# A change to a kernel

A Trainium2 kernel in raw Bass. Each change is traced through the code before it is run; then its result is given, and at the end why.

## The inputs

From the reference program:

~~~python
kernel_name = 'mk_vit_tower_cls_d2_tok_img768_r4_572872'
~~~

The reference program's inputs, by name, type and shape:

~~~text
x: float32 [32, 3, 112, 112]
cls_tok: float32 [1, 1, 192]
L0_tok_W: float32 [192, 768]
L0_attn_V_w: float32 [16, 192]
L0_attn_U_w: float32 [192, 16]
L0_attn_E1_w: float32 [64, 192]
L0_attn_E1_b: float32 [64]
L0_attn_E2_w: float32 [3, 64]
L0_attn_E2_b: float32 [3]
L0_attn_a_base: float32 [192]
L0_attn_a_delta: float32 [192]
L0_attn_C_w: float32 [192, 192]
L0_attn_G_w: float32 [192, 192]
L0_attn_G_b: float32 [192]
L0_ffn_Wg: float32 [192, 8]
L0_ffn_W1: float32 [8, 192, 768]
L0_ffn_b1: float32 [8, 768]
L0_ffn_W2: float32 [8, 768, 192]
L0_ffn_b2: float32 [8, 192]
L1_attn_Wqr: float32 [192, 192]
L1_attn_Wqi: float32 [192, 192]
L1_attn_Wkr: float32 [192, 192]
L1_attn_Wki: float32 [192, 192]
L1_attn_Wv: float32 [192, 192]
L1_ffn_enc_w: float32 [192, 64]
L1_ffn_enc_b: float32 [64]
L1_ffn_sw_w: float32 [64, 8]
L1_ffn_sw_b: float32 [8]
L1_ffn_w1: float32 [8, 192, 64]
L1_ffn_b1: float32 [8, 64]
L1_ffn_w2: float32 [8, 64, 192]
L1_ffn_b2: float32 [8, 192]
~~~

## The kernel

This version passes the check below. Parts that the changes do not touch are left out, as marked.

~~~python
from contextlib import ExitStack
import concourse.bass as bass
from concourse import mybir
ALU = mybir.AluOpType
ACT = mybir.ActivationFunctionType
AX = mybir.AxisListType
F32 = mybir.dt.float32
I32 = mybir.dt.int32
P = 128
B, T, D = 32, 50, 192
FG = 96
HALF = 64
CB = 8
CT = CB * T
CW = CB * HALF
TILES = CB // 2
CHUNKS = B // CB
NT = B // 2
KC = 6
E = 8
# ... lines 21 to 24 left out
HEADS, DH = 12, 16
HG = 3
EPS = 1e-5
HW = 2 * T
# ... lines 29 to 31 left out
MOE_TILES = 2 * B * T // P + E - 1
TABLE = MOE_TILES + 4
# ... lines 34 to 39 stand in the diff
OFF = 1e18
def build(nc, A, out):
    with ExitStack() as ctx:
        here = [SBUF_START]
        def sb(name, shape, dt=F32):
            size = 4
            for n in shape[1:]:
                size *= n
            t = nc.alloc_sbuf_tensor_at(name, shape, dt, offset=here[0])
            here[0] += -(-size // 32) * 32
            return t
        def sem(name):
            return ctx.enter_context(nc.semaphore(name))
# ... lines 53 to 56 left out
        ps = ctx.enter_context(nc.psum_tensor("ps", [P, 8, 512], F32))
# ... lines 58 to 77 left out
        def two(name, shape, dt=F32):
            return [sb(f"{name}{u}", shape, dt) for u in range(2)]
        stats = two("stats", [P, TILES, 6])
        meanvar = two("meanvar", [P, TILES, 2])
        rstd = two("rstd", [P, TILES])
        x_tok = two("x_tok", [P, TILES, D])
        xT = two("xT", [FG + E, 2, CW])
        h = sb("h", [P, NT, D])
        ramp = sb("ramp", [P, TABLE])
# ... lines 87 to 91 left out
        row_index = sb("row_index", [P, 1])
        in_first = sb("in_first", [P, 1])
        in_second = sb("in_second", [P, 1])
        valid = sb("valid", [P, 1])
        skip = sb("skip", [P, 1])
        region = sb("region", [P, E])
# ... lines 98 to 102 left out
        best = two("best", [P, TILES])
        second_exp = two("second_exp", [P, TILES])
        rank = two("rank", [P, TILES, E])
        others = two("others", [P, TILES, E])
        chosen = two("chosen", [P, TILES + 1, E])
        row_of = two("row_of", [P, TILES, E])
        row_sum = two("row_sum", [P, 2, TILES])
# ... lines 110 to 120 stand in the diff
        n_tiles = sb("n_tiles", [P, E])
        ones_e = sb("ones_e", [P, E])
        tiles_to = sb("tiles_to", [P, E])
        tile_expert = sb("tile_expert", [P, TABLE])
        tiles_behind = sb("tiles_behind", [P, TABLE])
        live = sb("live", [P, TABLE])
        tile_row = sb("tile_row", [P, TABLE])
        load_row = sb("load_row", [P, TABLE])
# ... lines 129 to 135 stand in the diff
        zT = two("zT", [RE + 16, CW])
        gelu_e = two("gelu_e", [64, CT])
        lam = two("lam", [FG, 2, CW])
        sT = two("sT", [FG, 2, CW])
# ... lines 140 to 146 stand in the diff
        b1 = sb("b1", [P, E, HC])
        w2 = sb("w2", [P, E, HC * D])
# ... lines 149 to 151 left out
        behind = sb("behind", [P, TABLE, E - 1])
        here[0] = shared
        wq = sb("wq", [FG, 2, HG * P])
# ... lines 155 to 163 left out
        tiles_at = here[0]
        s_hidT = two("s_hidT", [P, 4, CW])
# ... lines 166 to 172 stand in the diff
        b1_act_now = two("b1_act_now", [P, HC // 2])
        b1_dve_now = two("b1_dve_now", [P, HC // 2])
        hidT = two("hidT", [P, HC, P])
        ys = two("ys", [P, D])
        here[0] = max(here[0], layer_two_at)
        q = two("q", [P, HG, CW])
        vals = two("vals", [P, CB, HEADS // 2, 2, VW])
# ... lines 180 to 183 left out
        y_first = two("y_first", [P, TILES, D])
        y_second = two("y_second", [P, TILES, D])
        squares = two("squares", [P, HEADS, 2, T])
        sc_max = two("sc_max", [P, TILES * HEADS])
        probsT = two("probsT", [P, HEADS // 2, P])
        inv_sum = two("inv_sum", [P, HEADS])
# ... lines 190 to 193 left out
        s_sum = two("s_sum", [P, TILES])
        s_prob = two("s_prob", [P, TILES])
# ... lines 196 to 203 stand in the diff
        embedded = sem("embedded")
        ident_zero = sem("ident_zero")
# ... lines 206 to 217 left out
        route_step = sem("route_step")
        second_done = sem("second_done")
        chosen_done = sem("chosen_done")
# ... lines 221 to 227 stand in the diff
        null_zero = sem("null_zero")
        tails_zero = sem("tails_zero")
# ... lines 230 to 239 left out
        xs_in = sem("xs_in")
# ... lines 241 to 243 left out
        w1_act_done = sem("w1_act_done")
        w1_dve_done = sem("w1_dve_done")
        hidT_act_done = sem("hidT_act_done")
# ... lines 247 to 253 stand in the diff
        moe_added = sem("moe_added")
# ... lines 255 to 317 left out
        h_done = sem("h_done")
# ... lines 319 to 325 stand in the diff
            return bass.AP(ap.tensor, ap.offset, [list(ap.ap[0]), [0, n], *map(list, ap.ap[1:])])
        def count(cc, u):
            return 2 * cc + u + 1
        def chunk_of(buf, cc, u):
            return buf[:, bass.ds((2 * cc + u) * TILES, TILES), :]
        def tile_of(buf, cc, u, i):
            return buf[:, bass.ds((2 * cc + u) * TILES + i, 1), :].rearrange("p i d -> p (i d)")
        def spread(ap, n):
            return bass.AP(ap.tensor, ap.offset, [*map(list, ap.ap), [0, n]])
# ... lines 335 to 355 left out
        def zero_tails(engine, experts):
            engine.wait_ge(next_rows_done, 1)
            for e in experts:
                row = engine.value_load(next_row_int[0:1, e:e + 1], min_val=0, max_val=NULL_ROW - P)
                engine.dma_start(xs_dram[bass.ds(row, P), :], zeros[:, :]).then_inc(
                    tails_zero if experts[0] == 0 else act_tails_zero, 16)
        with nc.Block() as block:
            @block.sync
            def _(sp):
                def load_patches(c):
                    sp.dma_start(patches[c % 2][:, :, :], A["patches"][c]).then_inc(patches_in[c % 2], 16)
                def load_expert(e):
                    sp.dma_start(w1_low[:, e, :], A["W1_low"][e]).then_inc(w_in, 16)
                    sp.dma_start(w1_high[:, e, :], A["W1_high"][e]).then_inc(w_in, 16)
# ... lines 370 to 377 stand in the diff
                                 A["patches"][0][:, :, 2 * P * half:2 * P * half + 2 * P]
                                 ).then_inc(patches_in[0] if half else first_patches_in, 16)
                sp.wait_ge(cls_zero, 1)
                for row in (0, HALF):
                    sp.dma_start(cls[row:row + 1, :], A["cls"]).then_inc(cls_in, 16)
                load_patches(1)
                for dst, src in loads:
                    sp.dma_start(dst, src).then_inc(load, 16)
# ... lines 386 to 388 left out
                for c in range(2, CHUNKS):
                    sp.wait_ge(patch_done, c - 1)
                    load_patches(c)
                for e in range(E // 2, E):
                    load_expert(e)
                sp.wait_ge(const_done, 1)
                sp.dma_start(xs_dram[NULL_ROW:NULL_ROW + P, :], zeros[:, :]).then_inc(null_zero, 16)
                sp.wait_ge(patch_done, CHUNKS)
                for dst, src in late_loads:
                    sp.dma_start(dst, src).then_inc(late_in, 16)
                sp.wait_ge(off_done, 1)
                for e in range(E):
                    sp.dma_start(s_w1[FG + e:FG + e + 1, 1, R1 * e:R1 * e + R1], A["s_b1"][e:e + 1, :]).then_inc(late_in, 16)
                zero_tails(sp, range(E // 2))
                sp.wait_ge(table_done, 1)
                loads_of = [sp.value_load(load_row_int[0:1, v:v + 1], min_val=0, max_val=ROWS - P) for v in range(2)]
                sp.wait_ge(null_zero, 16)
                sp.wait_ge(tails_zero, 16 * (E // 2))
                sp.wait_ge(act_tails_zero, 16 * (E // 2))
                for u in range(2):
                    sp.wait_ge(scattered[u], MOVES * PAIRS)
                for v in range(2):
# ... lines 411 to 430 stand in the diff
                        sp.dma_start(
                            out[CT * c:CT * c + CT, :].rearrange("(i two t) d -> two t i d", two=2, t=T)[half],
                            out_tok[c % 2][HALF * half:HALF * half + T, :, :]).then_inc(out_done, 16)
                sp.wait_ge(out_done, 32 * CHUNKS)
            @block.gpsimd
            def _(pool):
# ... lines 437 to 442 left out
                nc.gpsimd.iota(ramp_int[:, :], [[1, TABLE]], base=0, channel_multiplier=0).then_inc(ramp_done, 1)
# ... lines 444 to 465 left out
                def scatter(u, tiles):
                    for i in tiles:
                        for k in range(2):
                            nc.gpsimd.indirect_dma_start(
                                out=xs_dram[:, :], out_offset=bass.IndirectOffsetOnAxis(ap=rows[u][:, k, i:i + 1], axis=0),
                                in_=x2_tok[u][:, i, :], in_offset=None, bounds_check=ROWS - 1,
                                oob_is_err=False).then_inc(scattered[u], 16)
                for u in range(2):
                    inverse_deviation(0, u, count(0, u))
                for pair in range(PAIRS):
# ... lines 476 to 479 left out
                    pool.wait_ge(rows_done, count(pair, 0))
                    scatter(0, range(TILES - 1))
                    if pair < PAIRS - 1:
                        inverse_deviation(0, 1, count(pair + 1, 1))
                    scatter(0, range(TILES - 1, TILES))
                    pool.wait_ge(rows_done, count(pair, 1))
                    scatter(1, range(TILES))
                for u in range(2):
                    pool.wait_ge(scattered[u], MOVES * PAIRS)
                pool.wait_ge(table_done, 1)
                for u in range(2):
# ... lines 491 to 520 stand in the diff
            def _(pe):
                def turn(norm, u, banks, n):
                    pe.wait_ge(x_done[norm], n)
                    for g in range(2):
                        for i in range(TILES):
                            mm = pe.transpose(ps[0:FG, banks + g, P * i:P * i + P],
                                              (x2_tok if norm == 1 else x_tok)[u][:, i, FG * g:FG * g + FG],
                                              ident[:, :])
                        mm.then_inc(xT_in_psum[norm], 1)
                def group_there(norm, n, g):
                    pe.wait_ge(xT_done[norm], 2 * n - 1 + g)
                pe.wait_ge(first_load, 16)
                X = [0, 4]
                Y = [2, 6]
                def embed(pair, u, tiles=range(TILES)):
                    if pair or u:
                        pe.wait_ge(patches_in[u], 16 * pair + 16)
                    else:
                        pe.wait_ge(first_patches_in, 16)
                    if pair:
                        pe.wait_ge(tanh_g_done, count(pair - 1, u))
# ... lines 542 to 679 left out
                for cc in range(PAIRS):
# ... lines 681 to 716 left out
                    def scores(t):
                        u, i = divmod(t, TILES)
                        if t < 2:
                            pe.wait_ge(kk_act_done, 2 * count(cc, t))
# ... lines 721 to 728 stand in the diff
                                                   kk[u][32 * r:32 * r + 32, j, 2 * i + b, :, :],
                                                   start=True, stop=True)
                        mm.then_inc(scores_in_psum, 1)
                    normed(0)
                    queries_keys(0, range(HG))
# ... lines 734 to 741 left out
                    for t in range(2 * TILES + 1):
                        if t < 2 * TILES:
# ... lines 744 to 751 left out
                            for pr in range(HEADS // 2):
                                h0 = HEADS * i + 2 * pr
                                mm = pe.transpose(ps[:, W[t % 2] + pr // 3, P * (pr % 3):P * (pr % 3) + P],
                                                  sc[u][:, h0:h0 + 2, :].rearrange("p h k -> p (h k)"), ident[:, :])
                            mm.then_inc(pT_in_psum, 1)
                        if t >= 1:
                            u, i = divmod(t - 1, TILES)
                            slot = (t - 1) % 2
                            pe.wait_ge(pT_act_done, 8 * cc + t)
# ... lines 761 to 768 stand in the diff
                            mm.then_inc(ctx_in_psum, 1)
# ... lines 770 to 814 left out
            def _(act):
# ... lines 816 to 823 left out
                X = [0, 4]
                Y = [2, 6]
                for cc in range(PAIRS):
# ... lines 827 to 832 left out
                    for u in range(2):
                        act.wait_ge(bu_done, 2 * cc + u + 1)
                        for g in range(2):
                            last = nc.scalar.activation(seqs(lam[u][:, g, :]), packed(ps[0:FG, X[u] + g, 0:CT]),
# ... lines 837 to 839 left out
                        for g in range(2):
                            last = nc.scalar.activation(seqs(lam[u][:, g, :]), seqs(lam[u][:, g, :]),
# ... lines 842 to 871 left out
                with act.Fori(0, MOE_TILES // 2) as tt:
                    for v in range(2):
# ... lines 874 to 876 left out
                        for m in range(3):
                            last = nc.scalar.activation(hidT[v][:, m, :], ps[:, 4 + 2 * v, P * m:P * m + P],
# ... lines 879 to 886 left out
                for cc in range(PAIRS):
# ... lines 888 to 891 left out
                    def low_values(u):
                        act.wait_ge(v_in_psum, count(cc, u))
                        for bank in range(2):
                            last = nc.scalar.copy(
# ... lines 896 to 960 left out
            def _(dve):
                X = [0, 4]
                Y = [2, 6]
                nc.vector.memset(cls[:, :], 0.0).then_inc(cls_zero, 1)
                for u in range(2):
                    nc.vector.memset(lam[u][:, :, :], 0.0)
                    nc.vector.memset(zT[u][RE:RE + 16, :], 0.0)
# ... lines 968 to 974 stand in the diff
                nc.vector.tensor_copy(ramp[:, :], ramp_int[:, :]).then_inc(ramp_copied, 1)
                dve.wait_ge(ramp_copied, 1)
                nc.vector.tensor_scalar(in_first[:, :], row_index[:, :], float(T), None, ALU.is_lt)
                nc.vector.tensor_scalar(in_second[:, :], row_index[:, :], float(HALF), None, ALU.is_ge).then_inc(ramp_copied, 1)
                dve.wait_ge(ramp_copied, 2)
                nc.vector.scalar_tensor_tensor(in_second[:, :], row_index[:, :], float(HALF + T), in_second[:, :],
                                               ALU.is_lt, ALU.mult).then_inc(ramp_copied, 1)
                dve.wait_ge(ramp_copied, 3)
# ... lines 983 to 988 stand in the diff
                nc.vector.tensor_scalar(next_row[:, :], ramp[:, 0:E], float(SLOTS), None, ALU.mult)
                for u in range(2):
                    last = nc.vector.memset(chosen[u][:, TILES, :], 0.0)
                last.then_inc(const_done, 1)
# ... lines 993 to 999 stand in the diff
                nc.vector.tensor_scalar(half_e2_b[:, :], e2_b[:, :], 0.5, None, ALU.mult).then_inc(lam_coef_done, 1)
                dve.wait_ge(tanh_done, 1)
                nc.vector.tensor_scalar(lam_scale[:, :], tanh_delta[:, :], 0.25, None, ALU.mult).then_inc(lam_coef_done, 1)
                nc.vector.scalar_tensor_tensor(lam_mid[:, :], tanh_delta[:, :], 0.5, a_base[:, :], ALU.mult,
                                               ALU.add).then_inc(lam_mid_done, 1)
                dve.wait_ge(lam_mid_done, 1)
                nc.vector.tensor_scalar(lam_bias[:, :], lam_mid[:, :], 0.5, None, ALU.mult).then_inc(lam_coef_done, 1)
                def norm_stats(norm, u, src, n):
                    for i in range(TILES):
                        last = nc.vector.bn_stats(stats[u][:, i, :], src(i))
                    last.then_inc(stats_done[norm], 1)
                    dve.wait_ge(stats_done[norm], n)
                    for i in range(TILES):
                        last = nc.vector.bn_aggr(meanvar[u][:, i, :], stats[u][:, i, :])
                    last.then_inc(var_done[norm], 1)
# ... lines 1015 to 1021 stand in the diff
                    n = count(pair, u)
                    def src(i):
                        return h_plus_x[u][:, i, :]
                    dve.wait_ge(patch_done, n)
                    nc.vector.tensor_tensor(tok(h_plus_x[u]), tokv(X[u]), spread_tiles(cls[:, :]),
                                            ALU.add).then_inc(embedded, 1)
# ... lines 1028 to 1031 left out
                    nc.vector.tensor_tensor(h_plus_x[u][:, :, :], h_plus_x[u][:, :, :], x_tok[u][:, :, :],
                                            ALU.add).then_inc(hx_done, 1)
# ... lines 1034 to 1036 left out
                for cc in range(PAIRS):
                    if cc == PAIRS - 1:
                        nc.vector.memset(s_w1[FG:FG + E, 1, :], -OFF).then_inc(off_done, 1)
                    for u in range(2):
                        n = 2 * cc + u + 1
                        dve.wait_ge(tanh_lam_done, n)
                        for g in range(2):
                            last = nc.vector.tensor_scalar(seqs(lam[u][:, g, :]), seqs(lam[u][:, g, :]), 0.5, 0.5,
                                                           ALU.mult, ALU.add)
                        last.then_inc(lam_done, 1)
                        dve.wait_ge(lam_done, n)
                        dve.wait_ge(bu_done, n)
                        for g in range(2):
                            last = nc.vector.tensor_tensor_scan(sT[u][:, g, :], lam[u][:, g, :], ps[0:FG, Y[u] + g, :],
                                                                0.0, ALU.mult, ALU.add)
                        last.then_inc(scan_done, 1)
                    for u in range(2):
# ... lines 1054 to 1056 left out
                        nc.vector.scalar_tensor_tensor(gelu_y[u][:, :, :], tanh_g[u][:, :, :], 1.0, gelu_y[u][:, :, :],
                                                       ALU.add, ALU.mult).then_inc(gated_done, 1)
                        dve.wait_ge(gated_done, n)
                        dve.wait_ge(hx_done, n)
                        nc.vector.scalar_tensor_tensor(h[:, bass.ds((2 * cc + u) * TILES, TILES), :],
                                                       gelu_y[u][:, :, :], 0.5, h_plus_x[u][:, :, :],
                                                       ALU.mult, ALU.add).then_inc(h_done, 1)
                        dve.wait_ge(h_done, n)
# ... lines 1065 to 1070 stand in the diff
                        k = ROW_STEPS * (2 * cc + u)
                        got = ps[:, Y[u], 64:64 + TILES * E].rearrange("p (i e) -> p i e", e=E)
                        dve.wait_ge(ranks_in_psum, n)
                        nc.vector.tensor_tensor(row_of[u][:, :, :], got, repeat(next_row[:, :], TILES),
                                                ALU.add).then_inc(row_step, 1)
                        dve.wait_ge(row_step, k + 1)
                        nc.vector.tensor_tensor(next_row[:, :], ps[:, Y[u], 64 + TILES * E:64 + (TILES + 1) * E],
                                                next_row[:, :], ALU.add).then_inc(row_step, 1)
                        nc.vector.tensor_tensor(rank[u][:, :, :], chunk_of(all_first, cc, u), row_of[u][:, :, :],
                                                ALU.mult).then_inc(row_step, 1)
                        nc.vector.tensor_tensor(others[u][:, :, :], chunk_of(all_second, cc, u), row_of[u][:, :, :],
                                                ALU.mult).then_inc(row_step, 1)
                        dve.wait_ge(row_step, k + 4)
                        nc.vector.tensor_reduce(row_sum[u][:, 0, :], rank[u][:, :, :], AX.X, ALU.add)
# ... lines 1085 to 1093 stand in the diff
                        k = ROUTE_STEPS * (2 * cc + u)
                        if u == 1 and cc == PAIRS - 1:
                            rows_of(0)
                        dve.wait_ge(logits_in_psum, n)
                        nc.vector.tensor_reduce(r_max[u][:, :], got, AX.X, ALU.max).then_inc(route_step, 1)
                        dve.wait_ge(route_step, k + 1)
                        nc.vector.tensor_tensor(r_shift[u][:, :, :], got, spread(r_max[u][:, :], E),
                                                ALU.subtract).then_inc(r_shifted, 1)
                        first, second = chunk_of(all_first, cc, u), chunk_of(all_second, cc, u)
                        gates = chunk_of(all_gates, cc, u)
                        dve.wait_ge(r_shifted, n)
                        nc.vector.scalar_tensor_tensor(rank[u][:, :, :], r_shift[u][:, :, :], TIE,
# ... lines 1106 to 1114 stand in the diff
                        nc.vector.scalar_tensor_tensor(others[u][:, :, :], first, -2.0, r_exp[u][:, :, :],
                                                       ALU.mult, ALU.add).then_inc(route_step, 1)
                        nc.vector.tensor_reduce(r_sum[u][:, :], r_exp[u][:, :, :], AX.X, ALU.add).then_inc(route_step, 1)
                        dve.wait_ge(route_step, k + 5)
                        nc.vector.tensor_reduce(second_exp[u][:, :], others[u][:, :, :], AX.X, ALU.max).then_inc(route_step, 1)
                        dve.wait_ge(route_step, k + 6)
                        nc.vector.reciprocal(gates[:, :, 0], r_sum[u][:, :]).then_inc(route_step, 1)
                        dve.wait_ge(route_step, k + 7)
                        nc.vector.tensor_tensor(rank[u][:, :, :], others[u][:, :, :], spread(second_exp[u][:, :], E),
                                                ALU.is_equal).then_inc(route_step, 1)
                        dve.wait_ge(route_step, k + 8)
                        nc.vector.tensor_tensor(gates[:, :, 1], second_exp[u][:, :], gates[:, :, 0], ALU.mult)
                        dve.wait_ge(route_step, k + 9)
                        nc.vector.tensor_tensor(rank[u][:, :, :], rank[u][:, :, :], repeat(expert_rank[:, :], TILES),
                                                ALU.mult).then_inc(route_step, 1)
                        dve.wait_ge(route_step, k + 10)
                        nc.vector.tensor_reduce(best[u][:, :], rank[u][:, :, :], AX.X, ALU.max).then_inc(route_step, 1)
                        dve.wait_ge(route_step, k + 11)
# ... lines 1133 to 1144 left out
                def linked(ins):
                    steps[0] += 1
                    ins.then_inc(table_step, 1)
                    dve.wait_ge(table_step, steps[0])
# ... lines 1149 to 1165 left out
                linked(nc.vector.scalar_tensor_tensor(load_row[:, :], tile_row[:, :], -float(NULL_ROW), live[:, :],
                                                      ALU.add, ALU.mult))
                nc.vector.tensor_scalar(load_row_int[:, :], load_row[:, :], float(NULL_ROW), None, ALU.add)
                nc.vector.tensor_copy(tile_expert_int[:, :], tile_expert[:, :]).then_inc(table_done, 1)
                dve.wait_ge(table_done, 1)
                dve.wait_ge(w_in, WEIGHTS)
                for v in range(2):
                    e = dve.value_load(tile_expert_int[0:1, v:v + 1], min_val=0, max_val=E - 1)
# ... lines 1174 to 1186 stand in the diff
                    nc.vector.tensor_copy(high_now[v][:, :], w1_high[:, bass.ds(e, 1), :].rearrange("p e n -> p (e n)")
                                          ).then_inc(w1_dve_done, 1)
                with dve.Fori(0, MOE_TILES // 2) as tt:
                    for v in range(2):
                        dve.wait_ge(ys_in_psum, YSP0 + 2 * tt + v - 1)
                        dve.wait_ge(hid_in_psum, 2 * tt + v + 1)
                        dve.wait_ge(w1_dve_done, 2 * tt + v + 1)
                        for m in range(3):
                            last = nc.vector.tensor_scalar(hidT[v][:, 3 + m, :], ps[:, 5 + 2 * v, P * m:P * m + P],
                                                           b1_dve_now[v][:, m:m + 1], 0.0, ALU.add, ALU.max)
# ... lines 1197 to 1205 stand in the diff
                                                ALU.add).then_inc(ys_done, 1)
                dve.wait_ge(ys_in_psum, YSP0 + MOE_TILES)
                dve.wait_ge(vals_zero, 1)
                for u in range(2):
                    nc.vector.memset(vals[u][0:HALF, :, :, 0, DH:VW], 1.0)
                    nc.vector.memset(vals[u][HALF:P, :, :, 1, DH:VW], 1.0)
                    nc.vector.memset(xeT[u][0:R1, :], 0.0)
                    nc.vector.memset(xeT[u][R1:R1 + 1, :], 1.0)
                    nc.vector.memset(sc[u][:, :, T:HALF], 0.0)
# ... lines 1215 to 1228 stand in the diff
                                tile_of(h, pair, u, i), ALU.mult, ALU.add)
                        last.then_inc(added, 1)
                        dve.wait_ge(added, count(pair, u))
                    norm_stats(2, u, lambda i: tile_of(h, pair, u, i), count(pair, u))
                def start(pair):
                    add_experts(pair, 0)
                    norm_apply(2, 0, lambda i: tile_of(h, pair, 0, i), count(pair, 0))
# ... lines 1236 to 1238 left out
                for cc in range(PAIRS):
# ... lines 1240 to 1244 left out
                    def high_values(u):
                        dve.wait_ge(v_in_psum, count(cc, u))
                        for bank in range(2):
                            last = nc.vector.tensor_copy(
# ... lines 1249 to 1340 left out
                    for u in range(2):
# ... lines 1342 to 1346 left out
                        for i in range(TILES):
                            last = nc.vector.scalar_tensor_tensor(
# ... lines 1349 to 1415 left out
~~~

## The check

Each version is built for the chip and then run in the instruction-level simulator with its race detector on. The run must end, and the outputs must be finite and agree with the reference within bounds. A version can fail by a data race, a semaphore race, a deadlock, NaN or inf, wrong values, a read of memory that it has not written, or a refusal by the build. The simulator fills memory that was never written with NaN and refuses most reads of bytes that still belong to an earlier tile.

## Change 1, to the kernel above

~~~diff
--- before.py
+++ after.py
@@ -34,6 +34,8 @@
 MOST_TILES = SLOTS // P - 1
 NULL_ROW = E * SLOTS
 ROWS = NULL_ROW + P
+ROW = D + 2
+Y_ROWS = NT * P
 SKIP = float(1 << 20)
 SBUF_START = 16512
 TIE = -2.0 ** -25
@@ -110,11 +112,11 @@
         rows = two("rows", [P, 2, TILES], I32)
         all_first = sb("all_first", [P, NT, E])
         all_second = sb("all_second", [P, NT, E])
-        all_rows = sb("all_rows", [P, 2, NT])
-        row_move = sb("row_move", [P, 2, NT])
-        moved = sb("moved", [P, E])
-        y_sum = sb("y_sum", [P, 2, NT])
-        y_rows = sb("y_rows", [P, 2, NT], I32)
+        place = sb("place", [P, NT])
+        second_part = sb("second_part", [P, 1])
+        y_place = two("y_place", [P, 1])
+        y_place_now = two("y_place_now", [P, 1], I32)
+        is_second = two("is_second", [P, 1])
         all_gates = sb("all_gates", [P, NT, 2])
         counts = sb("counts", [P, E])
         steps128 = sb("steps128", [P, MOST_TILES])
@@ -129,7 +131,7 @@
         tile_expert_int = sb("tile_expert_int", [P, TABLE], I32)
         load_row_int = sb("load_row_int", [P, TABLE], I32)
         next_row_int = sb("next_row_int", [P, E], I32)
-        zeros = sb("zeros", [P, D])
+        zeros = sb("zeros", [P, ROW])
         shared = here[0]
         patches = two("patches", [P, KC, CW])
         h_plus_x = two("h_plus_x", [P, TILES, D])
@@ -140,7 +142,7 @@
         gelu_at = here[0]
         gelu_y = two("gelu_y", [P, TILES, D])
         tanh_g = two("tanh_g", [P, TILES, D])
-        x2_tok = two("x2_tok", [P, TILES, D])
+        x2_tok = two("x2_tok", [P, TILES, ROW])
         experts_at = here[0]
         w1_low = sb("w1_low", [P, E, HID])
         w1_high = sb("w1_high", [P, E, HID // 2])
@@ -166,7 +168,7 @@
         out_tok = two("out_tok", [P, TILES, D])
         layer_two_at = here[0]
         here[0] = tiles_at
-        xs = two("xs", [P, D + HALF])
+        xs = two("xs", [P, D + HALF + 2])
         xsT = two("xsT", [P, 2, P])
         low_now = two("low_now", [P, HID])
         high_now = two("high_now", [P, HID // 2])
@@ -196,8 +198,8 @@
         s_rank = two("s_rank", [P, TILES, E])
         s_best = two("s_best", [P, TILES])
         s_onehot = two("s_onehot", [P, TILES, E])
-        xs_dram = nc.dram_tensor("xs_dram", (ROWS, D), F32, kind="Internal").ap()
-        ys_dram = nc.dram_tensor("ys_dram", (MOE_TILES * P, D), F32, kind="Internal").ap()
+        xs_dram = nc.dram_tensor("xs_dram", (ROWS, ROW), F32, kind="Internal").ap()
+        ys_dram = nc.dram_tensor("ys_dram", (2 * Y_ROWS, D), F32, kind="Internal").ap()
         first_load = sem("first_load")
         load = sem("load")
         cls_in = sem("cls_in")
@@ -221,7 +223,10 @@
         ranks_in_psum = sem("ranks_in_psum")
         rows_done = sem("rows_done")
         off_done = sem("off_done")
-        y_rows_done = sem("y_rows_done")
+        place_done = sem("place_done")
+        is_second_done = sem("is_second_done")
+        y_place_done = sem("y_place_done")
+        y_place_now_done = sem("y_place_now_done")
         ramp_copied = sem("ramp_copied")
         row_step = sem("row_step")
         scattered = [sem("scattered0"), sem("scattered1")]
@@ -247,7 +252,8 @@
         hidT_dve_done = sem("hidT_dve_done")
         ys_in_psum = sem("ys_in_psum")
         ys_done = sem("ys_done")
-        ys_stored = sem("ys_stored")
+        ys_stored = [sem("ys_stored0"), sem("ys_stored1")]
+        ys_free = sem("ys_free")
         vals_zero = sem("vals_zero")
         gathered = [[sem(f"gathered_{name}{u}") for u in range(2)] for name in ("first", "second")]
         first_added = sem("first_added")
@@ -319,7 +325,7 @@
         tanh_done = sem("tanh_done")
         out_done = sem("out_done")
         PAIRS = CHUNKS // 2
-        STORED0, YS0, YSP0 = 16, 2, 2
+        FREE0, YS0, YSP0 = 2, 2, 2
         MOVES = 2 * TILES * 16
         ROUTE_STEPS, ROW_STEPS = 11, 5
         def repeat(ap, n):
@@ -370,8 +376,8 @@
                     sp.dma_start(w2[:, e, :], A["W2"][e]).then_inc(w_in, 16)
                     sp.dma_start(b2[:, e, :], A["b2"][e].to_broadcast([P, D])).then_inc(w_in, 16)
                 def load_rows(v, row):
-                    sp.dma_start(xs[v][:, 0:D], xs_dram[bass.ds(row, P), :]).then_inc(xs_in, 16)
-                    sp.dma_start(xs[v][:, D:D + HALF], xs_dram[bass.ds(row, P), P:D]).then_inc(xs_in, 16)
+                    sp.dma_start(xs[v][:, 0:D], xs_dram[bass.ds(row, P), 0:D]).then_inc(xs_in, 16)
+                    sp.dma_start(xs[v][:, D:D + HALF + 2], xs_dram[bass.ds(row, P), P:ROW]).then_inc(xs_in, 16)
                 sp.dma_start(w_tok[:, :, :], A["w_tok"]).then_inc(first_load, 16)
                 for half in range(2):
                     sp.dma_start(patches[0][:, :, 2 * P * half:2 * P * half + 2 * P],
@@ -411,20 +417,33 @@
                     load_rows(v, loads_of[v])
                 for v in range(2):
                     sp.wait_ge(xsT_in_psum, v + 1)
+                    sp.wait_ge(y_place_done, v + 1)
                     row = sp.value_load(load_row_int[0:1, v + 2:v + 3], min_val=0, max_val=ROWS - P)
                     load_rows(v, row)
                 with sp.Fori(0, MOE_TILES // 2) as tt:
                     for v in range(2):
                         sp.wait_ge(xsT_in_psum, 2 * tt + v + 3)
+                        sp.wait_ge(y_place_done, 2 * tt + v + 3)
                         row = sp.value_load(load_row_int[0:1, bass.ds(2 * tt + 4 + v, 1)], min_val=0, max_val=ROWS - P)
                         load_rows(v, row)
-                    for v in range(2):
-                        sp.wait_ge(ys_done, YS0 + 2 * tt + v + 1)
-                        sp.dma_start(ys_dram[bass.ds((2 * tt + v) * P, P), :], ys[v][:, :]).then_inc(ys_stored, 16)
-                sp.wait_ge(ys_stored, STORED0 + 16 * MOE_TILES)
+                for v in range(2):
+                    sp.wait_ge(ys_stored[v], 8 * MOE_TILES)
                 sp.wait_ge(w1_act_done, MOE_TILES + 2)
                 sp.wait_ge(w1_dve_done, MOE_TILES + 2)
                 sp.wait_ge(xs_in, 32 * TABLE)
+                def load_ys(c):
+                    for k in range(2):
+                        for half in range(2):
+                            first = k * Y_ROWS + c * TILES * P
+                            sp.dma_start(
+                                (y_first, y_second)[k][c % 2][HALF * half:HALF * half + T, :, :],
+                                ys_dram[first:first + TILES * P, :].rearrange("(i p) d -> p i d", p=P)[HALF * half:HALF * half + T]
+                            ).then_inc(gathered[k][c % 2], 16)
+                for c in range(2):
+                    load_ys(c)
+                for c in range(2, CHUNKS):
+                    sp.wait_ge(moe_added, c - 1)
+                    load_ys(c)
                 for c in range(CHUNKS):
                     sp.wait_ge(out_ready, c + 1)
                     for half in range(2):
@@ -491,30 +510,20 @@
                     nc.gpsimd.memset(q[u][:, :, :], 0.0)
                     last = nc.gpsimd.memset(vals[u][:, :, :, :, :], 0.0)
                 last.then_inc(vals_zero, 1)
-                def fetch(pair, u, k):
-                    for i in range(TILES):
-                        t = (2 * pair + u) * TILES + i
+                for tt in range(MOE_TILES // 2):
+                    for v in range(2):
+                        pool.wait_ge(y_place_now_done, 2 * tt + v + 1)
+                        pool.wait_ge(ys_done, YS0 + 2 * tt + v + 1)
                         nc.gpsimd.indirect_dma_start(
-                            out=(y_first, y_second)[k][u][:, i, :], out_offset=None, in_=ys_dram[:, :],
-                            in_offset=bass.IndirectOffsetOnAxis(ap=y_rows[:, k, t:t + 1], axis=0),
-                            bounds_check=MOE_TILES * P - 1, oob_is_err=False).then_inc(gathered[k][u], 16)
-                pool.wait_ge(y_rows_done, 1)
-                pool.wait_ge(ys_stored, STORED0 + 16 * MOE_TILES)
-                pool.wait_ge(w1_act_done, MOE_TILES + 2)
-                pool.wait_ge(w1_dve_done, MOE_TILES + 2)
-                fetch(0, 0, 0)
-                fetch(0, 0, 1)
-                fetch(0, 1, 0)
+                            out=ys_dram[:, :], out_offset=bass.IndirectOffsetOnAxis(ap=y_place_now[v][:, 0:1], axis=0),
+                            in_=ys[v][:, :], in_offset=None, bounds_check=2 * Y_ROWS - 1,
+                            oob_is_err=False).then_inc(ys_stored[v], 16)
+                    for v in range(2):
+                        pool.wait_ge(ys_stored[v], 16 * tt + 16)
+                        pool.sem_inc(ys_free, 1)
                 for pair in range(PAIRS):
                     inverse_deviation(2, 0, count(pair, 0))
-                    if pair == 0:
-                        fetch(0, 1, 1)
                     inverse_deviation(2, 1, count(pair, 1))
-                    if pair < PAIRS - 1:
-                        for u in range(2):
-                            pool.wait_ge(moe_added, count(pair, u))
-                            fetch(pair + 1, u, 0)
-                            fetch(pair + 1, u, 1)
                     for u in range(2):
                         inverse_deviation(3, u, count(pair, u))
             @block.tensor
@@ -721,8 +730,8 @@
                             pe.wait_ge(kk_dve_done, count(cc, t))
                         else:
                             pe.wait_ge(squares_done, 8 * cc + t - 1)
-                        for b in range(2):
-                            for j in range(HG):
+                        for j in range(HG):
+                            for b in range(2):
                                 for r in range(4):
                                     mm = pe.matmul(ps[HALF * b:HALF * b + HALF, W[t % 2] + r, HW * j:HW * j + HW],
                                                    q[u][32 * r:32 * r + 32, j, P * i + HALF * b:P * i + HALF * b + HALF],
@@ -761,8 +770,8 @@
                             pe.wait_ge(pT_dve_done, 8 * cc + t)
                             if t >= 3:
                                 pe.wait_ge(ctx_scaled, 8 * cc + t - 2)
-                            for b in range(2):
-                                for pr in range(HEADS // 2):
+                            for pr in range(HEADS // 2):
+                                for b in range(2):
                                     mm = pe.matmul(ps[HALF * b:HALF * b + HALF, W[slot] + 2, 2 * VW * pr:2 * VW * pr + 2 * VW],
                                                    probsT[slot][:, pr, HALF * b:HALF * b + HALF],
                                                    vals[u][:, 2 * i + b, pr, :, :], start=True, stop=True)
@@ -968,7 +977,9 @@
                     nc.vector.memset(xT[u][0:FG, :, :], 0.0)
                     last = nc.vector.memset(xT[u][FG:FG + 1, :, :], 1.0)
                 last.then_inc(pads_done, 1)
-                nc.vector.memset(zeros[:, :], 0.0)
+                nc.vector.memset(zeros[:, 0:D], 0.0)
+                nc.vector.memset(zeros[:, D:ROW], SKIP)
+                nc.vector.memset(second_part[:, :], float(Y_ROWS))
                 nc.vector.memset(ones_e[:, :], 1.0)
                 dve.wait_ge(ramp_done, 2)
                 nc.vector.tensor_copy(row_index[:, :], row_index_int[:, :])
@@ -983,6 +994,9 @@
                 nc.vector.tensor_tensor(valid[:, :], in_first[:, :], in_second[:, :], ALU.add).then_inc(ramp_copied, 1)
                 dve.wait_ge(ramp_copied, 4)
                 nc.vector.tensor_scalar(skip[:, :], valid[:, :], -SKIP, SKIP, ALU.mult, ALU.add)
+                nc.vector.tensor_scalar(place[:, :], ramp[:, 0:NT], float(P), None, ALU.mult).then_inc(ramp_copied, 1)
+                dve.wait_ge(ramp_copied, 5)
+                nc.vector.tensor_scalar(place[:, :], place[:, :], row_index[:, 0:1], None, ALU.add).then_inc(place_done, 1)
                 nc.vector.tensor_scalar(expert_rank[:, :], ramp[:, 0:E], -1.0, float(E), ALU.mult, ALU.add)
                 nc.vector.tensor_scalar(steps128[:, :], ramp[:, 0:MOST_TILES], float(P), None, ALU.mult)
                 nc.vector.tensor_scalar(region[:, :], ramp[:, 0:E], float(SLOTS), None, ALU.mult)
@@ -993,7 +1007,7 @@
                 dve.wait_ge(later_done, 1)
                 nc.vector.tensor_scalar(every[:, :], every[:, :], valid[:, 0:1], None, ALU.mult)
                 nc.vector.tensor_scalar(later[:, :], later[:, :], valid[:, 0:1], None, ALU.mult).then_inc(rank_maps_done, 1)
-                for started, at in ((ys_stored, STORED0), (ys_done, YS0),
+                for started, at in ((ys_free, FREE0), (ys_done, YS0),
                                     (ys_in_psum, YSP0)):
                     dve.sem_inc(started, at)
                 dve.wait_ge(load, LOADED)
@@ -1015,7 +1029,7 @@
                 def norm_apply(norm, u, src, n):
                     dve.wait_ge(rstd_done[norm], n)
                     for i in range(TILES):
-                        last = nc.vector.tensor_scalar((x2_tok if norm == 1 else x_tok)[u][:, i, :], src(i), meanvar[u][:, i, 0:1],
+                        last = nc.vector.tensor_scalar((x2_tok if norm == 1 else x_tok)[u][:, i, 0:D], src(i), meanvar[u][:, i, 0:1],
                                                        rstd[u][:, i:i + 1], ALU.subtract, ALU.mult)
                     last.then_inc(x_done[norm], 1)
                 def embedded_norm(pair, u):
@@ -1065,6 +1079,8 @@
                         norm_stats(1, u, lambda i: tile_of(h, cc, u, i), n)
                         if cc:
                             dve.wait_ge(scattered[u], MOVES * cc)
+                        dve.wait_ge(place_done, 1)
+                        nc.vector.tensor_copy(x2_tok[u][:, :, D], place[:, bass.ds((2 * cc + u) * TILES, TILES)])
                         norm_apply(1, u, lambda i: tile_of(h, cc, u, i), n)
                     def rows_of(u):
                         n = count(cc, u)
@@ -1085,9 +1101,7 @@
                         nc.vector.tensor_reduce(row_sum[u][:, 1, :], others[u][:, :, :], AX.X, ALU.add).then_inc(row_step, 1)
                         dve.wait_ge(row_step, k + 5)
                         nc.vector.tensor_scalar(rows[u][:, :, :], row_sum[u][:, :, :], valid[:, 0:1], skip[:, 0:1],
-                                                ALU.mult, ALU.add)
-                        nc.vector.tensor_scalar(all_rows[:, :, bass.ds((2 * cc + u) * TILES, TILES)], row_sum[u][:, :, :],
-                                                valid[:, 0:1], skip[:, 0:1], ALU.mult, ALU.add).then_inc(rows_done, 1)
+                                                ALU.mult, ALU.add).then_inc(rows_done, 1)
                     for u in range(2):
                         n = count(cc, u)
                         got = ps[:, Y[u], 0:TILES * E].rearrange("p (i e) -> p i e", e=E)
@@ -1106,9 +1120,9 @@
                                                        repeat(expert_rank[:, :], TILES),
                                                        ALU.is_ge, ALU.mult).then_inc(route_step, 1)
                         dve.wait_ge(route_step, k + 2)
-                        nc.vector.tensor_reduce(best[u][:, :], rank[u][:, :, :], AX.X, ALU.max).then_inc(route_step, 1)
+                        nc.vector.tensor_reduce(x2_tok[u][:, :, D + 1], rank[u][:, :, :], AX.X, ALU.max).then_inc(route_step, 1)
                         dve.wait_ge(route_step, k + 3)
-                        nc.vector.tensor_tensor(first, rank[u][:, :, :], spread(best[u][:, :], E),
+                        nc.vector.tensor_tensor(first, rank[u][:, :, :], spread(x2_tok[u][:, :, D + 1], E),
                                                 ALU.is_equal).then_inc(route_step, 1)
                         dve.wait_ge(route_step, k + 4)
                         dve.wait_ge(r_exp_done, n)
@@ -1174,13 +1188,16 @@
                     nc.vector.tensor_copy(b1_dve_now[v][:, :], b1[:, bass.ds(e, 1), 3:6].rearrange("p e m -> p (e m)"))
                     nc.vector.tensor_copy(high_now[v][:, :], w1_high[:, bass.ds(e, 1), :].rearrange("p e n -> p (e n)")
                                           ).then_inc(w1_dve_done, 1)
-                linked(nc.vector.tensor_tensor(moved[:, :], tiles_to[:, :], n_tiles[:, :], ALU.subtract))
-                linked(nc.vector.scalar_tensor_tensor(moved[:, :], moved[:, :], float(P), region[:, :], ALU.mult, ALU.subtract))
-                for k, onehot in enumerate((all_first, all_second)):
-                    linked(nc.vector.tensor_tensor(onehot[:, :, :], onehot[:, :, :], repeat(moved[:, :], NT), ALU.mult))
-                    linked(nc.vector.tensor_reduce(row_move[:, k, :], onehot[:, :, :], AX.X, ALU.add))
-                linked(nc.vector.tensor_tensor(y_sum[:, :, :], all_rows[:, :, :], row_move[:, :, :], ALU.add))
-                nc.vector.tensor_scalar(y_rows[:, :, :], y_sum[:, :, :], valid[:, 0:1], None, ALU.mult).then_inc(y_rows_done, 1)
+                def next_place(v, tile, n):
+                    nc.vector.tensor_scalar(is_second[v][:, :], xs[v][:, D + HALF + 1:D + HALF + 2], tile_expert[:, tile],
+                                            float(E), ALU.add, ALU.not_equal).then_inc(is_second_done, 1)
+                    dve.wait_ge(is_second_done, n)
+                    nc.vector.scalar_tensor_tensor(y_place[v][:, :], is_second[v][:, :], second_part[:, 0:1],
+                                                   xs[v][:, D + HALF:D + HALF + 1], ALU.mult,
+                                                   ALU.add).then_inc(y_place_done, 1)
+                dve.wait_ge(xs_in, 64)
+                for v in range(2):
+                    next_place(v, slice(v, v + 1), v + 1)
                 def next_w1(v, tile):
                     e = dve.value_load(tile_expert_int[0:1, tile], min_val=0, max_val=E - 1)
                     nc.vector.tensor_copy(b1_dve_now[v][:, :], b1[:, bass.ds(e, 1), 3:6].rearrange("p e m -> p (e m)"))
@@ -1197,9 +1214,15 @@
                         last.then_inc(hidT_dve_done, 1)
                         dve.wait_ge(hidT_dve_done, 2 * tt + v + 1)
                         next_w1(v, bass.ds(2 * tt + 2 + v, 1))
+                    dve.wait_ge(ys_free, FREE0 + 2 * tt)
+                    dve.wait_ge(xs_in, 64 * tt + 128)
+                    for v in range(2):
+                        dve.wait_ge(y_place_done, 2 * tt + v + 1)
+                        nc.vector.tensor_copy(y_place_now[v][:, :], y_place[v][:, :]).then_inc(y_place_now_done, 1)
+                        dve.wait_ge(y_place_now_done, 2 * tt + v + 1)
+                        next_place(v, bass.ds(2 * tt + 2 + v, 1), 2 * tt + v + 3)
                     for v in range(2):
                         e = dve.value_load(tile_expert_int[0:1, bass.ds(2 * tt + v, 1)], min_val=0, max_val=E - 1)
-                        dve.wait_ge(ys_stored, 32 * tt + 16)
                         dve.wait_ge(ys_in_psum, YSP0 + 2 * tt + v + 1)
                         nc.vector.tensor_tensor(ys[v][:, :], ps[:, 2 * v + 1, 0:D],
                                                 b2[:, bass.ds(e, 1), :].rearrange("p e d -> p (e d)"),
@@ -1215,14 +1238,16 @@
                 dve.wait_ge(xsT_done, MOE_TILES + 2)
                 dve.wait_ge(w1_act_done, MOE_TILES + 2)
                 dve.wait_ge(w1_dve_done, MOE_TILES + 2)
-                dve.wait_ge(ys_stored, STORED0 + 16 * MOE_TILES)
+                dve.wait_ge(xs_in, 32 * TABLE)
+                for v in range(2):
+                    dve.wait_ge(ys_stored[v], 8 * MOE_TILES)
                 for u in range(2):
                     last = nc.vector.memset(s_hidT[u][:, :, :].rearrange("p m (s t) -> p (m s) t", t=HALF)[:, :, T:HALF], 0.0)
                 last.then_inc(late_const, 1)
                 W = [0, 4]
                 def add_experts(pair, u):
                     for out_of, gate, added in ((y_first, 0, first_added), (y_second, 1, moe_added)):
-                        dve.wait_ge(gathered[gate][u], MOVES // 2 * (pair + 1))
+                        dve.wait_ge(gathered[gate][u], 32 * (pair + 1))
                         for i in range(TILES):
                             last = nc.vector.scalar_tensor_tensor(
                                 tile_of(h, pair, u, i), out_of[u][:, i, :], tile_of(all_gates, pair, u, i)[:, gate:gate + 1],
~~~

### Trace

1. The hunks, in order.
- `ROW = 194`, `Y_ROWS = 2048`.
- New `place`, `second_part`, `y_place`, `y_place_now`, `is_second`; the `y_rows` family goes.
- `zeros` and `x2_tok` widen to 194 columns, `xs` to 258.
- `xs_dram` becomes (ROWS, 194), `ys_dram` (4096, 192).
- New semaphores `place_done`, `is_second_done`, `y_place_done`, `y_place_now_done`, `ys_free`; `ys_stored` splits per slot; `FREE0 = 2`.
- `load_rows` brings two more columns; sp waits on `y_place_done`; the sp stores go; `load_ys` replaces the gathers.
- Pool scatters `ys[v]` and raises `ys_free`; `fetch` goes.
- Two PE loop nests swap order.
- DVE fills `zeros`, `second_part`, `place`, writes `x2_tok` columns 192 and 193, adds `next_place`, changes the waits on `ys_stored` and `gathered`.

2. Counts. `MOE_TILES = 3200 // 128 + 7 = 32`, `TABLE = 36`, 16 trips, `PAIRS = 2`. `ys_stored[v]` gains 16 per trip, 256 in all, equal to `8 * MOE_TILES`. `ys_free` runs 2, then +2 per trip; DVE waits for 2, 4, ..., 32 on trips 0, 1, ..., 15. `y_place_done` gains 2 before the loop and 32 inside, 34; sp's last wait is `2*15 + 1 + 3 = 34`. `xs_in` ends at 128 + 16·64 = 1152 = `32 * TABLE`; DVE's last wait is 64·15 + 128 = 1088. `gathered[k][u]` gains 32 per chunk, matching `32 * (pair + 1)`. All are reachable.

3. Column 192 of `x2_tok`. The copy of `place` follows `dve.wait_ge(scattered[u], MOVES * cc)`, so the previous scatter has finished reading. It precedes several DVE semaphore steps that end in `rows_done`, which pool waits for before `scatter`. `place` is ordered by `place_done`. Value: 128·tile + partition, at most 128·15 + 113 for a valid row, below 2048.

4. Column 193. The reduce writes `x2_tok[u][:, :, D + 1]`, and `dve.wait_ge(route_step, k + 3)` stands before the `is_equal` that reads it. The write comes after the same `scattered[u]` wait for this `cc`. PE's `turn` reads only columns 0 to 191. `best` is still written by the second reduce before `route_step >= k + 11`; its reader is in lines left out. The stored value is `E - e` for first expert e. In `next_place`, `(E - e) + tile_expert != E` is 0 exactly when the tile's expert is the first choice, so first outputs land at `place`, second ones at `place + 2048`, below the bound 4095. Tail and null rows carry `SKIP` in both columns, giving an index above 2^20, dropped by `oob_is_err=False`. `second_part` is written early and ordered by the `ramp_copied` waits. The scalar `tile_expert[:, ds]` is an fp32 SBUF operand at a register offset, in a `Fori` that already uses such offsets on tensor operands; the Trainium skill does not say whether a pointer scalar may have one.

5. Which tile is in `xs[v]` at `next_place`? Before the loop: `xs_in >= 64`. Could loads of tiles 2, 3 fill that count? They wait on `y_place_done >= v + 1`, which comes only after this wait, so 64 means tiles 0 and 1 are complete. Tile 2 goes into `xs[0]` after `y_place_done >= 1`, and that op follows the `is_second` read through its own wait. Trip 0: `xs_in >= 128` needs tiles 0 to 3; tile 4 waits for `y_place_done >= 3`, raised later in that trip. Trip 7: 576 = 32·18, tiles 0 to 17, with tile 18 held by `y_place_done >= 17`. Trip 15: tiles 32, 33 read, entries inside `TABLE`. Each wait value is exact at the time it is met.

6. PE also waits on `xs_in`, in lines left out; the new sp waits only delay loads. Is there a cycle? Tiles 2tt+2 and 2tt+3 need `y_place_done` 2tt+1 and 2tt+2, raised in DVE trip tt−1, and `xsT_in_psum` for tiles 2tt, 2tt+1, which DVE's `hid_in_psum` wait in trip tt already implies. `ys_free >= 2 + 2tt` needs the scatters of trip tt−1, which need `ys_done` from DVE trip tt−1. These `y_place_done` and `ys_free` edges lead back to an earlier DVE trip.

7. Slot reuse. `y_place_now[v]` and `ys[v]` are rewritten in trip tt only after `ys_free >= FREE0 + 2*tt`; pool raises it after `ys_stored[v] >= 16*tt + 16`, a full count with one DMA in flight per semaphore. `y_place[v]` is copied behind `y_place_done` and rewritten behind `y_place_now_done`. `is_second[v]` is rewritten after the wait on `y_place_done`, which covers its reader. Pool's reads are behind `y_place_now_done` and `ys_done`.

8. `load_ys`. It follows `ys_stored[v] >= 256` for both v, plus sp's `w1_*` waits, which now do the work of the removed pool `w1_*` waits, and its `xs_in` wait. Rows read: 128·(4c + i) + p for p in 0..49 and 64..113, in both halves; each is one token's first or second output, written once. Chunk 2 waits `moe_added >= 1`, chunk 3 `>= 2`, so `gathered[k][0]` stays at 32 until its first waiter has passed. These waits precede `out_ready`, but `add_experts(0, u)` needs nothing later from sp.

9. What does `add_experts` read? `out_of[u][:, i, :]`, all 128 partitions of `y_first[u]` and `y_second[u]`. The old gather wrote `[u][:, i, :]` in full, with `y_rows` multiplied by `valid` so pad rows fetched row 0. `load_ys` writes only partitions 0..49 and 64..113. Partitions 50..63 and 114..127 get no write under these names in any printed line. The first such read is `y_first[0][:, 0, :]` in `start(0)`.

10. What lies in those bytes? `here[0] = shared` restarts layer two over the region of `patches`, `h_plus_x`, `x2_tok` and the expert weights, and `y_first` is placed after `q` and `vals` inside that sweep. The exact tile beneath depends on lines left out. Either the bytes belong to an earlier tile or were never written; in both cases the read is of memory `y_first` has not written. The diff adds no memset for these rows. The shifted offsets also change nothing about that.

11. PE reorders. In `scores`, bank `W + r` is still written by one row group r; with r innermost, neighbours go to different banks, and b selects other quadrants. Each matmul has `start=True, stop=True` on its own columns; the Trainium skill, PSUM — Partial Sum Buffer, states that the first-matmul flag clears bits and leaves data. The context matmuls alternate halves of one bank as column tiles with full rows, which is allowed. The last matmul still carries the increment.

12. Space. Growth is under 400 bytes per partition before `shared` and 64 for `x2_tok`, against 416 bytes freed; the total cannot be formed.

13. Weighing. Counts, slot reuse and index values close. The one fault followed through is step 9: a read of 28 pad partitions of `y_first[0]` that `load_ys` no longer fills, certain on every schedule once the expert loop ends. A build refusal of the register-offset scalar would come earlier but has no printed support. The forecast is a refused read of bytes not written under that name at the first `add_experts`.

Verdict before the run: it reads memory that it has not written, or goes out of bounds (chance of passing: 17 in 100).

### Result

The version read memory that it had not written, or went out of bounds.

~~~text
RuntimeError: Attempt to read data for sbuf tensor y_first0_206 (id: 163) accessed memory that's potentially conflicting with
  - w2_163 (line 50, 
~~~

## Trying a fix

Step 9 found it: `y_first0_206` (id 163) is read where `load_ys` leaves partitions 50..63 and 114..127 unwritten. The bytes beneath belong to `w2_163`, named at line 50 before the message is cut. `y_second` has the same gap, so both need finite pad rows.

~~~diff
--- before.py
+++ after.py
@@ -440,4 +440,11 @@
                                 ys_dram[first:first + TILES * P, :].rearrange("(i p) d -> p i d", p=P)[HALF * half:HALF * half + T]
                             ).then_inc(gathered[k][c % 2], 16)
+                for k in range(2):
+                    for u in range(2):
+                        for half in range(2):
+                            sp.dma_start(
+                                (y_first, y_second)[k][u][HALF * half + T:HALF * half + HALF, :, :],
+                                repeat(zeros[HALF * half + T:HALF * half + HALF, 0:D], TILES)
+                            ).then_inc(gathered[k][u], 16)
                 for c in range(2):
                     load_ys(c)
@@ -1248,5 +1255,5 @@
                 def add_experts(pair, u):
                     for out_of, gate, added in ((y_first, 0, first_added), (y_second, 1, moe_added)):
-                        dve.wait_ge(gathered[gate][u], 32 * (pair + 1))
+                        dve.wait_ge(gathered[gate][u], 32 * (pair + 2))
                         for i in range(TILES):
                             last = nc.vector.scalar_tensor_tensor(
~~~

Zeros reach all 28 pad partitions of the four buffers after the expert loop's waits, and later loads leave them alone. They add 32 to each `gathered` semaphore, so its waits become 64 and 96, the full totals issued by then. No tile grows. The risks are the repeated source pattern in a DMA and a second fault, such as a race or ownership conflict, that the early stop hid. Chance of passing: 66 in 100.

The patched version passed the check.

The run confirms that zeros in the pad rows of all four buffers close the fault, with waits of 64 and 96 on `gathered`; the patched version was not run on a chip. It cures the fault: every partition that `add_experts` reads is now written. It keeps the whole change and gives up only eight extra DMAs placed ahead of the first `load_ys`. The feared second fault and the risk of the repeated source did not show in the check.

## Why change 1 failed

The rule comes from the check: most reads of bytes that still belong to an earlier tile are refused, so as a rule every partition that a consumer reads needs a write under the new tile's name. Before the change `fetch` gave that write by gathering `[u][:, i, :]` in full, pad rows included, since `y_rows` multiplied by `valid` sent those to row 0.

On a chip the read would likely return old bytes, by the message `w2` data, and add them, scaled by the gates, to pad rows of `h`. The output DMA stores only partitions 0..49 and 64..113 of `out_tok`; whether the pad rows affect those depends on unprinted lines (not run).

The trace in hindsight. The forecast was right, and step 9 decided it. Two counts are false, without effect on the verdict. Step 2 calls 1088 DVE's last `xs_in` wait; it is the last inside the loop, and the diff adds one after it for `32 * TABLE`, 1152, which is also reached. Step 12 gives 416 bytes freed; `all_rows`, `row_move`, `y_sum` and `y_rows` at 128 each and `moved` at 32 make 544, and the step leaves out 64 bytes of growth for `xs`. Step 10 left the owner of the bytes to left-out lines; the message, as far as it is printed, names `w2`, an earlier tile. Step 6 (PE waits on `xs_in`), step 4 (the reader of `best`) and step 12 rested on left-out lines. The open doubt of step 4, the register-offset scalar `tile_expert[:, tile]`, is settled for the build: it was accepted and stands in the patched version, which passed; that settles nothing about the chip.

To carry over. When a DMA that filled a whole tile is replaced by one that loads only the valid rows, compare the partitions written with the partitions each consumer reads, above all where the tile reuses the bytes of an earlier tile. Either fill the remaining partitions separately and make the consumer wait for that fill too, or widen the load, which then needs the matching DRAM rows written too, or narrow the consumer's read to the partitions that are written.
